# A change to a kernel

A Trainium2 kernel in raw Bass. Each change is traced through the code before it is run; then its result is given, and at the end why.

## The inputs

From the reference program:

~~~python
kernel_name = 'mk_gnn_preln_d1_gnn_r8_25a263'
_drawn_inputs = setup_inputs
def setup_inputs(seed: int=0):
    np.random.seed(seed)
    _w = jnp.asarray
    def _rec_inputs():
        import jax
        import jax.numpy as jnp
        _gk = jax.random.key(seed)
        x = -0.0001006 + 1 * jax.random.normal(jax.random.fold_in(_gk, 1), (6250, 96), jnp.float32)
        _s = jax.random.randint(jax.random.fold_in(_gk, 2), (100000,), 0, 6250, jnp.int32)
        _d = jax.random.randint(jax.random.fold_in(_gk, 3), (100000,), 0, 6250, jnp.int32)
        _loop = jnp.arange(6250, dtype=jnp.int32)
        src = jnp.concatenate([_s, _d, _loop])
        dst = jnp.concatenate([_d, _s, _loop])
        _o = jnp.argsort(dst, stable=True)
        src = src[_o]
        dst = dst[_o]
        edge_attr_96 = -4.21973e-05 + 0.999841 * jax.random.normal(jax.random.fold_in(_gk, 12), (206250, 96), jnp.float32)
        return (x, src, dst, edge_attr_96)
    x, src, dst, edge_attr_96 = _rec_inputs()
    def _L0_gnn_setup():
        import jax, jax.numpy as jnp
        import numpy as np
        N_NODES = 6250
        N_EDGES = 100000
        EMB = 96
        HID = 2 * EMB
        key = jax.random.key(seed)
        ks = jax.random.split(key, 8)
        h = jax.random.normal(ks[0], (N_NODES, EMB), dtype=jnp.float32)
        edge_attr = jax.random.normal(ks[1], (N_EDGES, EMB), dtype=jnp.float32)
        src = jax.random.randint(ks[2], (N_EDGES,), 0, N_NODES, dtype=jnp.int32)
        dst = jax.random.randint(ks[3], (N_EDGES,), 0, N_NODES, dtype=jnp.int32)
        W1 = jax.random.normal(ks[4], (EMB, HID), dtype=jnp.float32) * (1.0 / np.sqrt(EMB))
        b1 = jnp.zeros((HID,), dtype=jnp.float32)
        W2 = jax.random.normal(ks[5], (HID, EMB), dtype=jnp.float32) * (1.0 / np.sqrt(HID))
        b2 = jnp.zeros((EMB,), dtype=jnp.float32)
        eps = jnp.zeros((1,), dtype=jnp.float32)
        return {'h': h, 'edge_attr': edge_attr, 'src': src, 'dst': dst, 'W1': W1, 'b1': b1, 'W2': W2, 'b2': b2, 'eps': eps}
    _L0_gnn_all = _L0_gnn_setup()
    _L0_gnn_in = {k: v for k, v in _L0_gnn_all.items() if k in ('W1', 'b1', 'W2', 'b2', 'eps')}
    del _L0_gnn_all
    return {'x': x, 'src': src, 'dst': dst, 'edge_attr_96': edge_attr_96, 'L0_gnn_W1': _L0_gnn_in['W1'], 'L0_gnn_b1': _L0_gnn_in['b1'], 'L0_gnn_W2': _L0_gnn_in['W2'], 'L0_gnn_b2': _L0_gnn_in['b2'], 'L0_gnn_eps': _L0_gnn_in['eps']}
def setup_inputs(seed=0):
    import zlib
    import numpy as np
    out = dict(_drawn_inputs(seed))
    spreads = {'L0_gnn_b1': (0.0, 0.8), 'L0_gnn_b2': (0.0, 0.8)}
    factors = {}
    for name, (base, spread) in spreads.items():
        noise = np.random.default_rng([zlib.crc32(name.encode()), seed]).standard_normal(out[name].shape)
        drawn = base * np.exp(spread * noise) if base else spread * noise
        out[name] = jnp.asarray(drawn.astype(out[name].dtype))
    for name, factor in factors.items():
        out[name] = (out[name] * factor).astype(out[name].dtype)
    return out
~~~

## The kernel

This version passes the check below. Parts that the changes do not touch are left out, as marked.

~~~python
from contextlib import ExitStack
import concourse.bass as bass
from concourse import mybir
F32 = mybir.dt.float32
I32 = mybir.dt.int32
F16 = mybir.dt.float16
ALU = mybir.AluOpType
ACT = mybir.ActivationFunctionType
AX_X = mybir.AxisListType.X
P = 128
STEP = 32
TILE_NODES = 2
TPB = P // TILE_NODES
CHUNK = 16
CHUNKS = TPB // CHUNK
OCT = 8
OCTS = TPB // OCT
GROUP = 32
GROUPS = P // GROUP
GT = 10
TURN = 3
OBS = 4
WINS = 3
WINDOW = P // STEP
# ... lines 25 to 35 stand in the diff
def build(nc, x, src, dst, edge, w1, b1, w2, b2, eps, out):
    N, C = x.shape
    E = src.shape[0]
    H = w1.shape[1] // C
    NT = -(-N // P)
    NM = NT - GATHERED
    NLAST = N - (NT - 1) * P
    ZW = NT * TILE_NODES
    SAMPLES = -(-E // STEP)
    PAIRS = -(-NT // 2)
    MPAIRS = -(-NM // 2)
    GE = P * GT
    ELAST = E - GE
# ... lines 49 to 55 stand in the diff
    DREST = E - DP * DW
    assert 0 < DREST < DW and DW % STEP == 0 and P * DK >= SAMPLES + WINDOW
    LASTROW = SAMPLES
# ... lines 59 to 65 stand in the diff
        def pb(name, shape, dt=F32):
            return ctx.enter_context(nc.psum_tensor(name, shape, dt))
        def sem(name):
            return ctx.enter_context(nc.semaphore(name))
        keys_dram = nc.dram_tensor("packed_keys", [P * DK, STEP * 2], I32).ap()
        h_dram = nc.dram_tensor("h_rows", [NT * P, C], F32).ap()
        x_sb = sb("x_sb", [P, NT, C])
# ... lines 73 to 75 left out
        edge_home = sb("edges", [P, TURN, GROUPS, GT, C])
        edges = [edge_home[:, k, :, :, :] for k in range(TURN)]
        dst_sb = [sb(f"dst{k}", [P, GROUPS, GT], I32) for k in range(TURN)]
        gather_home = sb("gathered_edges", [P, 2, GROUPS, GT, C])
        gathered = [gather_home[:, k, :, :, :] for k in range(2)]
        gather_dst = [sb(f"gather_dst{k}", [P, GROUPS, GT], I32) for k in range(2)]
        gather_src = [sb(f"gather_src{k}", [P, GROUPS, GT], I32) for k in range(2)]
        z_home = sb("z", [P, CHUNKS, CHUNK, ZW], F16)
        lo_home = sb("lo_hot", [P, CHUNKS, CHUNK, P], F16)
        z = [z_home[:, k, :, :] for k in range(CHUNKS)]
        lo_hot = [lo_home[:, k, :, :] for k in range(CHUNKS)]
        hot = [sb(f"hot{k}", [P, GROUPS * GT, GROUP]) for k in range(3)]
        rel = [sb(f"rel{k}", [P, GROUPS, GT]) for k in range(3)]
# ... lines 89 to 93 left out
        scratch = [gathered[k].rearrange("p g t c -> p (g t c)").bitcast(I32) for k in range(2)]
        D = scratch[0][:, 0:DW + 1]
        S = scratch[1][:, 0:DW]
        steps = scratch[1][0:DP + 1, 0:DW]
        S_lo = scratch[1][:, DW:2 * DW]
        early = hot[2][:, :, :].rearrange("p t w -> p (t w)")
        bn = early[:, 0:6 * NT].rearrange("p (t s) -> p t s", s=6)
        picked = early[:, 6 * NT:6 * NT + 2 * GCOLS].rearrange("p (a q k) -> p a q k", a=2, k=2 * GROUPS)
# ... lines 102 to 130 left out
        xat = sb("xat", [P, GROUPS])
        xthr = sb("xthr", [P, GROUPS])
        xmask = sb("xmask", [P, GROUPS, GT])
        place_i = sb("place_i", [P, GT], I32)
        place = sb("place", [P, GT])
# ... lines 136 to 138 left out
        z_marks_i = sb("z_marks_i", [P, ZW], I32)
        z_marks = sb("z_marks", [P, ZW], F16)
        diff_i = sb("diff_i", [P, P], I32)
        ident = sb("ident", [P, P])
# ... lines 143 to 148 left out
        w1_sb = sb("w1_sb", [C, H, C])
        w2_sb = sb("w2_sb", [C, H, C])
        b1_sb = sb("b1_sb", [C, H])
        b2_sb = sb("b2_sb", [P, C])
        eps_sb = sb("eps_sb", [P, 1])
        agg = sb("agg", [P, 2 * C])
        aggT = sb("aggT", [C, P])
        hid = sb("hid", [C, H, P])
        ob = [sb(f"ob{k}", [P, C]) for k in range(OBS)]
        gather_agg = sb("gather_agg", [P, C])
        gather_aggT = sb("gather_aggT", [C, P])
        gather_hid = sb("gather_hid", [C, H, P])
        gather_ob = sb("gather_ob", [P, C])
# ... lines 162 to 164 left out
        agg_ps = [pb(f"agg_ps{k}", [P, 512]) for k in range(2)]
        mlp_ps = pb("mlp_ps", [P, 512])
        key_ps = pb("key_ps", [P, 512])
# ... lines 168 to 189 left out
        keep_ready = sem("keep_ready")
# ... lines 191 to 211 left out
        key_read = sem("key_read")
        z_ready = sem("z_ready")
        oct_done = sem("oct_done")
        oct_read = sem("oct_read")
# ... lines 216 to 219 left out
        edges_done = sem("edges_done")
        agg_done = sem("agg_done")
        sums_ready = sem("sums_ready")
        aggT_done = sem("aggT_done")
        aggT_ready = sem("aggT_ready")
        hid_done = sem("hid_done")
        hid_ready = sem("hid_ready")
        out_done = sem("out_done")
        out_ready = sem("out_ready")
# ... lines 229 to 231 left out
        gather_done = [sem(f"gather_done{k}") for k in range(2)]
        gather_rel = sem("gather_rel")
        gather_hot = sem("gather_hot")
        gather_summed = sem("gather_summed")
        gather_agg_read = sem("gather_agg_read")
        gather_aggT_done = sem("gather_aggT_done")
        gather_aggT_ready = sem("gather_aggT_ready")
        gather_hid_done = sem("gather_hid_done")
        gather_hid_ready = sem("gather_hid_ready")
        gather_out_done = sem("gather_out_done")
        gather_out_ready = sem("gather_out_ready")
# ... lines 243 to 260 left out
        g_aggT = sem("g_aggT_ready")
        g_hid_done = sem("g_hid_done")
        g_hid = sem("g_hid_ready")
        g_out_done = sem("g_out_done")
        g_out_ready = sem("g_out_ready")
        g_stored = sem("g_out_stored")
        ROWS = [slice(0, HALF), slice(HALF, NT)]
        def all_stored(engine):
            for k in range(OBS):
                engine.wait_ge(out_stored[k], 16 * len(range(k, NM, OBS)))
# ... lines 271 to 276 stand in the diff
        @block.sync
        def _(sp):
            sp.wait_ge(d_clear, 1)
            sp.dma_start(D[0:DP, :], bass.AP(dst.tensor, 0, [[DW, DP], [1, DW + 1]])).then_inc(d_in, 16)
            sp.dma_start(D[DP:DP + 1, 0:DREST], dst[DP * DW:E].rearrange("(o k) -> o k", o=1)).then_inc(d_in, 16)
# ... lines 282 to 284 left out
            sp.dma_start(x_sb[:, 0:HALF, :], x[0:HALF * P, :].rearrange("(t p) c -> p t c", p=P)).then_inc(x_in[0], 16)
            sp.dma_start(x_sb[:, HALF:NT - 1, :], x[HALF * P:(NT - 1) * P, :].rearrange("(t p) c -> p t c", p=P)).then_inc(x_in[1], 16)
            sp.wait_ge(x_clear, 1)
            sp.dma_start(x_sb[0:NLAST, NT - 1, :], x[(NT - 1) * P:N, :]).then_inc(x_in[1], 16)
# ... lines 289 to 291 left out
            with nc.allow_non_contiguous_dma(reason="bias of 192 values to columns"):
                sp.dma_start(b1_sb[:, :], b1.rearrange("(j c) -> c j", c=C)).then_inc(w_in, 16)
            sp.dma_start(w1_sb[:, :, :], w1.rearrange("k (j c) -> k j c", c=C)).then_inc(w_in, 16)
            sp.dma_start(w2_sb[:, :, :], w2.rearrange("(j k) c -> k j c", k=C)).then_inc(w_in, 16)
            sp.dma_start(b2_sb[:, :], b2.partition_broadcast(P)).then_inc(w_in, 16)
            sp.dma_start(eps_sb[:, :], eps.partition_broadcast(P)).then_inc(w_in, 16)
            def load(b):
                k = b % TURN
                for g in range(GROUPS):
                    e0 = sp.value_load(e_tab[0:1, b * GROUPS + g:b * GROUPS + g + 1], min_val=0, max_val=ELAST)
                    sp.dma_start(dst_sb[k][:, g, :], dst[bass.ds(e0, GE)].rearrange("(p t) -> p t", t=GT)).then_inc(ids_in[k], 16)
                    sp.dma_start(edge_rows(b)[:, g, :, :], edge[bass.ds(e0, GE), :].rearrange("(p t) c -> p t c", t=GT)).then_inc(edges_in[k], 16)
            def load_gathered(j):
                k = j % 2
                for g in range(GROUPS):
                    at = (NM + j) * GROUPS + g
                    e0 = sp.value_load(e_tab[0:1, at:at + 1], min_val=0, max_val=ELAST)
                    sp.dma_start(gather_src[k][:, g, :], src[bass.ds(e0, GE)].rearrange("(p t) -> p t", t=GT)).then_inc(gather_in[k], 16)
                    sp.dma_start(gathered[k][:, g, :, :], edge[bass.ds(e0, GE), :].rearrange("(p t) c -> p t c", t=GT)).then_inc(gather_in[k], 16)
                    sp.dma_start(gather_dst[k][:, g, :], dst[bass.ds(e0, GE)].rearrange("(p t) -> p t", t=GT)).then_inc(gather_ids_in[k], 16)
            def store(b):
                rows = min(P, N - b * P)
                sp.wait_ge(out_ready, b + 1)
                sp.dma_start(out[b * P:b * P + rows, :], ob[b % OBS][0:rows, :]).then_inc(out_stored[b % OBS], 16)
            def store_gathered(j):
                b = NM + j
                rows = min(P, N - b * P)
                sp.wait_ge(gather_out_ready, j + 1)
                sp.dma_start(out[b * P:b * P + rows, :], gather_ob[0:rows, :]).then_inc(gather_stored, 16)
# ... lines 321 to 333 left out
            for b in range(TURN, NM):
                sp.wait_ge(edges_done, b - TURN + 1)
# ... lines 336 to 338 left out
                if attached(b - TURN - 1) is not None and attached(b - TURN - 1) + 2 < GATHERED:
                    j = attached(b - TURN - 1)
                    sp.wait_ge(gather_summed, j + 1)
# ... lines 342 to 344 left out
                if attached(b - STORE_LAG) is not None:
                    store_gathered(attached(b - STORE_LAG))
            for b in range(NM - STORE_LAG, NM + 1):
                if attached(b) is not None and b >= NM - 1:
                    store_gathered(attached(b))
# ... lines 350 to 357 left out
            at = sp.alloc_register("edge_row")
# ... lines 359 to 365 left out
            def general_block(b, rows):
                with sp.Fori(0, passes) as r:
                    n = sp.snap(total_passes, min_val=0, max_val=NT * MAXR)
                    reached(g_edges_done, n)
                    for g in range(GROUPS):
# ... lines 371 to 374 left out
                        sp.dma_start(dst_sb[0][:, g, :], dst[bass.ds(e1, GE)].rearrange("(p t) -> p t", t=GT)).then_inc(g_ids_in, 16)
                        sp.dma_start(edges[0][:, g, :, :], edge[bass.ds(e1, GE), :].rearrange("(p t) c -> p t c", t=GT)).then_inc(g_edges_in, 16)
# ... lines 377 to 385 left out
        def _(pool):
            nc.gpsimd.iota(iota_i[:, :], [[1, P]], base=0, channel_multiplier=0).then_inc(iotas, 1)
            nc.gpsimd.iota(diff_i[:, :], [[1, P]], base=0, channel_multiplier=-1).then_inc(iotas, 1)
            nc.gpsimd.iota(z_marks_i[:, :], [[1, NT], [SPREAD, TILE_NODES]], base=0, channel_multiplier=0).then_inc(iotas, 1)
            nc.gpsimd.iota(base_i[:, :], [[SPREAD * TILE_NODES * P, PAIRS]], base=0, channel_multiplier=SPREAD * TILE_NODES).then_inc(iotas, 1)
            nc.gpsimd.iota(gbase_i[:, :], [[GROUP, GCOLS]], base=0, channel_multiplier=0).then_inc(iotas, 1)
            nc.gpsimd.iota(place_i[:, :], [[1, GT]], base=0, channel_multiplier=GT).then_inc(iotas, 1)
# ... lines 393 to 412 left out
            nc.gpsimd.tensor_scalar(eps_sb[:, :], eps_sb[:, :], 1.0, None, ALU.add).then_inc(eps_ready, 1)
            for k in range(2):
                pool.wait_ge(h_ready, k + 1)
                nc.gpsimd.tensor_tensor(x_sb[:, ROWS[k], :], x_sb[:, ROWS[k], :],
                                        b2_sb[:, :].rearrange("p (o c) -> p o c", o=1).broadcast_to([P, ROWS[k].stop - ROWS[k].start, C]),
                                        ALU.add).then_inc(bias_added, 1)
            fetched = WINS
            pool.wait_ge(h_stored, 32)
            for j in range(GATHERED):
                k = j % 2
                pool.wait_ge(gather_in[k], (j // 2 + 1) * (2 * 16 * GROUPS))
                for g in range(GROUPS):
                    for t in range(GT):
# ... lines 426 to 428 left out
                        nc.gpsimd.indirect_dma_start(
                            out=gathered[k][:, g, t, :], out_offset=None, in_=h_dram,
                            in_offset=bass.IndirectOffsetOnAxis(ap=gather_src[k][:, g, t:t + 1], axis=0),
                            compute_op=ALU.add).then_inc(gather_done[k], 16)
# ... lines 433 to 444 left out
            def general_block(b):
# ... lines 446 to 448 left out
                with pool.Fori(0, passes) as r:
# ... lines 450 to 452 left out
                    nc.gpsimd.tensor_scalar(xrow[:, :], xrow[:, :], 4.0, float(LASTROW), ALU.add, ALU.min).then_inc(g_row, 1)
# ... lines 454 to 459 left out
                    nc.gpsimd.tensor_scalar(keyT[0][:, :], win[0][:, :, 0], base[:, q:q + 1], 1.0 / SPREAD, ALU.subtract, ALU.mult).then_inc(g_keys, 1)
# ... lines 461 to 466 left out
        def _(v):
# ... lines 468 to 474 left out
            nc.vector.memset(x_sb[:, NT - 1, :], 0.0).then_inc(x_clear, 1)
# ... lines 476 to 489 left out
            def moments(t0, t1):
                for t in range(t0, t1):
                    last = nc.vector.bn_stats(bn[:, t, :], x_sb[:, t, :])
                return last
            def variance(k):
# ... lines 495 to 502 left out
                nc.vector.tensor_scalar(spread, spread, 1.0 / C, 1e-5, ALU.mult, ALU.add).then_inc(var_ready, 1)
# ... lines 504 to 526 left out
            nc.vector.tensor_copy(hist[:, :], key_ps[:, 0:PAIRS]).then_inc(hist_ready, 1)
            nc.vector.scalar_tensor_tensor(packed[:, :, 0], D[:, 0:DW], float(SPREAD), packed[:, :, 0], ALU.mult, ALU.add).then_inc(words_ready, 1)
            v.wait_ge(total_done, 1)
            nc.vector.tensor_copy(total, key_ps[0:PAIRS, P:2 * P]).then_inc(total_ready, 1)
# ... lines 531 to 550 left out
            nc.vector.tensor_copy(reach_row[:, :], key_ps[0:1, 2 * P:3 * P]).then_inc(spread_read, 1)
            normal(0)
            def pick(q):
# ... lines 554 to 556 left out
                nc.vector.tensor_scalar(keyT[q % 2][:, :], win[q % WINS][:, :, 0], base[:, q:q + 1], 1.0 / SPREAD, ALU.subtract, ALU.mult).then_inc(keys_ready, 1)
# ... lines 558 to 562 left out
            def passes_needed():
# ... lines 564 to 571 left out
                chain(nc.vector.tensor_scalar(need_i[:, 1:2], need[:, 1:2], float(GT * P // STEP) - 31.0, 31.0, ALU.subtract, ALU.max))
                nc.vector.tensor_scalar(need_i[:, 0:1], need_i[:, 0:1], 2, None, ALU.logical_shift_right)
                chain(nc.vector.tensor_scalar(need_i[:, 1:2], need_i[:, 1:2], 5, None, ALU.logical_shift_right))
                nc.vector.tensor_scalar(need[:, 3:4], keep[0:1, 0:1], -float(MAXR - 1), float(MAXR), ALU.mult, ALU.add)
                chain(nc.vector.tensor_copy(need[:, 0:2], need_i[:, 0:2]))
                chain(nc.vector.tensor_scalar(need[:, 0:1], need[:, 0:1], 1.0, 1.0, ALU.add, ALU.max))
# ... lines 578 to 580 left out
            def residual(k):
                v.wait_ge(eps_ready, 1)
                v.wait_ge(bias_added, k + 1)
                nc.vector.scalar_tensor_tensor(x_sb[:, ROWS[k], :], h_sb[:, ROWS[k], :], eps_sb[:, 0:1], x_sb[:, ROWS[k], :],
                                               ALU.mult, ALU.add).then_inc(res_ready, 1)
# ... lines 586 to 589 left out
            def keep_sorted():
                v.wait_ge(falls_done, 1)
                nc.vector.tensor_scalar(keep[:, :], mlp_ps[:, 2 * PAIRS:2 * PAIRS + 1], 0.0, None, ALU.is_equal).then_inc(keep_ready, 1)
            def relative(ids, at, buf, done, value):
                nc.vector.tensor_tensor(rel[buf][:, :, :], ids[:, :, :],
                                        gbase[:, at].rearrange("p (g o) -> p g o", o=1).broadcast_to([P, GROUPS, GT]),
                                        ALU.subtract).then_inc(done, 1)
                v.wait_ge(done, value)
            def compare(buf):
                return nc.vector.tensor_tensor(
                    hot[buf][:, :, :],
                    iota_w[:, :].rearrange("p (o w) -> p o w", o=1).broadcast_to([P, GROUPS * GT, GROUP]),
                    rel[buf][:, :, :].rearrange("p g (t o) -> p (g t) o", o=1).broadcast_to([P, GROUPS * GT, GROUP]), ALU.is_equal)
            def edge_hots(b):
                v.wait_ge(ids_in[b % TURN], (b // TURN + 1) * (16 * GROUPS))
                if b >= 2:
                    v.wait_ge(edges_done, b - 1)
                relative(dst_sb[b % TURN], slice(b * GROUPS, (b + 1) * GROUPS), b % 2, rel_ready, b + 1)
                compare(b % 2).then_inc(hot_ready, 1)
            def chunk(b, c):
                at = TPB * (b % 2) + CHUNK * c
                if b >= 1:
                    v.wait_ge(oct_done, b * OCTS + (2 * c + 2 - OCTS))
                one_hots(z[c], key2[b // 2 % 2][:, 0, at:at + CHUNK, :], z_marks, CHUNK, ZW)
                one_hots(lo_hot[c], key2[b // 2 % 2][:, 1, at:at + CHUNK, :], iota_z, CHUNK, P).then_inc(z_ready, 1)
            def finish(b):
                v.wait_ge(out_done, b + 1)
                if b >= OBS:
                    v.wait_ge(out_stored[b % OBS], 16 * (b // OBS))
                nc.vector.tensor_tensor(ob[b % OBS][:, :], x_sb[:, b, :], mlp_ps[:, OUT_AT:OUT_AT + C], ALU.add).then_inc(out_ready, 1)
            def gathered_hots(j):
                v.wait_ge(gather_ids_in[j % 2], (j // 2 + 1) * (16 * GROUPS))
                if j >= 1:
                    v.wait_ge(gather_summed, j)
                relative(gather_dst[j % 2], slice((NM + j) * GROUPS, (NM + j + 1) * GROUPS), 2, gather_rel, j + 1)
                compare(2).then_inc(gather_hot, 1)
            def finish_gathered(j):
# ... lines 627 to 633 stand in the diff
                    low_part(0)
                    residual(0)
                    low_part(1)
                    residual(1)
                v.wait_ge(key_read, b // 2 + 1)
                edge_hots(b)
# ... lines 640 to 667 stand in the diff
            v.reg_mov(total_passes, 0)
            value = v.alloc_register("vector_wait_value")
            def reached(signal, count):
                v.reg_mov(value, count)
                v.wait_ge(need_ready, 1)
                v.wait_ge(signal, value)
            REL_OPS = 4
            def general_block(b):
                groups = bass.ds(b * GROUPS, GROUPS)
                reached(g_edges_done, v.snap(total_passes, min_val=0, max_val=NT * MAXR))
                nc.vector.tensor_scalar(xat[:, :], e_raw[:, groups], float(ELAST + GE), None, ALU.subtract)
                with v.Fori(0, passes):
                    n = v.snap(total_passes, min_val=0, max_val=NT * MAXR)
                    reached(g_edges_done, n)
                    reached(g_ids_in, (n + 1) * (16 * GROUPS))
                    relative(dst_sb[0], groups, 0, g_rel, n * REL_OPS + 1)
                    nc.vector.tensor_scalar(xat[:, :], xat[:, :], float(GE), None, ALU.add).then_inc(g_rel, 1)
                    v.wait_ge(g_rel, n * REL_OPS + 2)
                    nc.vector.tensor_tensor(xmask[:, :, :],
                                            place[:, :].rearrange("p (o t) -> p o t", o=1).broadcast_to([P, GROUPS, GT]),
                                            xat[:, :].rearrange("p (g o) -> p g o", o=1).broadcast_to([P, GROUPS, GT]),
                                            ALU.is_lt).then_inc(g_rel, 1)
                    v.wait_ge(g_rel, n * REL_OPS + 3)
                    nc.vector.scalar_tensor_tensor(rel[0][:, :, :], xmask[:, :, :], 1e6, rel[0][:, :, :],
                                                   ALU.mult, ALU.add).then_inc(g_rel, 1)
# ... lines 693 to 695 left out
                    v.wait_ge(g_oct_done, n * OCTS)
                    for c in range(CHUNKS):
                        one_hots(z[c], key2[0][:, 0, CHUNK * c:CHUNK * (c + 1), :], z_marks, CHUNK, ZW)
# ... lines 699 to 701 left out
                reached(g_out_done, b + 1)
                nc.vector.tensor_tensor(ob[0][:, :], x_sb[:, bass.ds(b, 1), :].rearrange("p o c -> p (o c)"),
                                        mlp_ps[:, OUT_AT:OUT_AT + C], ALU.add).then_inc(g_out_ready, 1)
# ... lines 705 to 709 left out
        def _(act):
            def copy_keys(out, first, tiles):
                return nc.scalar.activation(
                    out[:, :, 0:tiles, :],
                    key_ps[:, 0:2 * P].rearrange("p (a t o) -> p a t o", a=2, o=1)[:, :, first:first + tiles, :].broadcast_to([P, 2, tiles, 2]),
                    ACT.Copy)
            def next_keys(q):
                act.wait_ge(turned, q + 1)
                if q >= 2:
                    act.wait_ge(z_ready, (2 * q - 2) * CHUNKS)
                copy_keys(key2[q % 2], 0, 2 * TPB).then_inc(key_read, 1)
            def read_octet(k, o):
                return nc.scalar.activation(
                    adj[k][:, :, 2 * OCT * o:2 * OCT * (o + 1)].rearrange("p h (t q) -> p t h q", q=2),
                    oct_ps[:, o % 2, :].rearrange("p (t w) -> p t w", w=P)[:, :, 0:ZW].rearrange("p t (h q) -> p t h q", q=2),
                    ACT.Copy, scale=1.0 / SCALE)
            def take_sums(k):
# ... lines 727 to 737 stand in the diff
            for k in range(2):
                act.wait_ge(var_ready, k + 1)
                nc.scalar.activation(rstd[:, ROWS[k]], stat[:, 2, ROWS[k]], ACT.Sqrt).then_inc(std_ready, 1)
                act.wait_ge(norm_ready, k + 1)
                for t in range(ROWS[k].start, ROWS[k].stop):
                    if t == KEYS_AFTER:
                        next_keys(0)
                    last = nc.scalar.activation(h_sb[:, t, :], x_sb[:, t, :], ACT.Relu, bias=shift[:, t:t + 1], scale=rstd[:, t:t + 1])
                last.then_inc(h_ready, 1)
# ... lines 747 to 780 stand in the diff
            act.reg_mov(total_passes, 0)
            def general_block(b, half):
                with act.Fori(0, passes):
                    n = act.snap(total_passes, min_val=0, max_val=NT * MAXR)
                    act.wait_ge(g_turned, n + 1)
                    act.wait_ge(g_z, n * CHUNKS)
                    copy_keys(key2[0], TPB * half, TPB).then_inc(g_key_read, 1)
                    act.wait_ge(g_slots_done, n)
                    for o in range(OCTS):
                        act.wait_ge(g_oct_done, n * OCTS + (o + 1))
                        read_octet(0, o).then_inc(g_oct_read, 1)
                    act.reg_add(total_passes, total_passes, 1)
# ... lines 793 to 801 stand in the diff
                    general_block(q * 2, 0)
                    general_block(q * 2 + 1, 1)
                general_block(NT - 1, 0)
        @block.tensor
        def _(pe):
            pe.wait_ge(consts, 1)
            pe.wait_ge(sample_hot, 1)
            for k in range(DK):
                last = nc.tensor.matmul(key_ps[:, 0:PAIRS], slo[:, k, :], shi[:, k, 0:PAIRS], start=(k == 0), stop=(k == DK - 1))
            last.then_inc(hist_done, 1)
            pe.wait_ge(hist_ready, 1)
            nc.tensor.matmul(key_ps[0:PAIRS, P:2 * P], hist[:, :], ones[:, :], start=True, stop=True).then_inc(total_done, 1)
            pe.wait_ge(total_ready, 1)
            for a, tri in ((0, below), (1, upto)):
                nc.tensor.matmul(mlp_ps[:, PAIRS * a:PAIRS * (a + 1)], tri, hist[:, :], start=True, stop=False)
                last = nc.tensor.matmul(mlp_ps[:, PAIRS * a:PAIRS * (a + 1)], total, below[0:PAIRS, 0:PAIRS], start=False, stop=True)
            last.then_inc(cnt_done, 1)
# ... lines 819 to 821 left out
            nc.tensor.transpose(key_ps[0:1, 2 * P:3 * P], reach1[:, :], ident[:, :]).then_inc(spread_done, 1)
            def turn_keys(k, w):
                nc.tensor.transpose(key_ps[:, 0:P], keyT[k][:, :], ident[:, :])
                return nc.tensor.transpose(key_ps[:, P:2 * P], win[w][:, :, 1].bitcast(F32), ident[:, :])
            def octet(o):
                for t in range(OCT):
                    at = OCT * (o % 2) + t
                    last = nc.tensor.matmul(oct_ps[:, o % 2, P * t:P * t + ZW], lo_hot[o // 2][:, at, :], z[o // 2][:, at, :], start=True, stop=True)
                return last
            def sum_edges(rows, hots, sums, fresh):
                for t in range(GT):
                    for g in range(GROUPS):
                        last = nc.tensor.matmul(sums[GROUP * g:GROUP * (g + 1), :], hots[:, g * GT + t, :], rows[:, g, t, :],
                                                start=fresh and t == 0, stop=False, skip_group_check=True)
                return last
            def sum_slots(buf, h0, h1):
                for h in range(h0, h1):
                    last = nc.tensor.matmul(agg_ps[buf][:, 0:2 * C], adj[buf][:, h, :], hl[:, h, :], start=False, stop=(h == NT - 1),
# ... lines 840 to 856 stand in the diff
                if q >= 1:
                    pe.wait_ge(key_read, q)
                turn_keys(q % 2, q % WINS).then_inc(turned, 1)
# ... lines 860 to 917 stand in the diff
                            pe.wait_ge(oct_read, b * OCTS)
                            if behind is not None:
                                pe.wait_ge(gather_agg_read, behind + 1)
                        last = sum_slots((b - 1) % 2, SLOT_CUTS[o], SLOT_CUTS[o + 1])
                        if SLOT_CUTS[o + 1] == NT:
                            last.then_inc(agg_done, 1)
# ... lines 924 to 929 stand in the diff
            total_passes = pe.alloc_register("tensor_passes")
            pe.reg_mov(total_passes, 0)
            def general_block(b):
                pe.wait_ge(g_sums, b)
                nc.tensor.matmul(agg_ps[0][:, 0:2 * C], zeros[:, :], hl[:, 0, :], start=True, stop=False, skip_group_check=True)
                with pe.Fori(0, passes):
# ... lines 936 to 939 left out
                    pe.wait_ge(g_edges_in, (n + 1) * (16 * GROUPS))
                    pe.wait_ge(g_hot, n + 1)
                    sum_edges(edges[0], hot[0], agg_ps[0][:, 0:C], False).then_inc(g_edges_done, 1)
                    for o in range(OCTS):
                        if o % 2 == 0:
                            pe.wait_ge(g_z, n * CHUNKS + (o // 2 + 1))
                        pe.wait_ge(g_oct_read, n * OCTS + o)
                        octet(o).then_inc(g_oct_done, 1)
                    pe.wait_ge(g_oct_read, (n + 1) * OCTS)
                    sum_slots(0, 0, NT).then_inc(g_slots_done, 1)
                    pe.reg_add(total_passes, total_passes, 1)
# ... lines 951 to 959 stand in the diff
                    general_block(b)
_INS = ["x", "src", "dst", "edge_attr_96", "L0_gnn_W1", "L0_gnn_b1", "L0_gnn_W2", "L0_gnn_b2", "L0_gnn_eps"]
def kernel(**inputs):
    import numpy as np
# ... lines 964 to 975 left out
~~~

## The check

Each version is built for the chip and then run in the instruction-level simulator with its race detector on. The run must end, and the outputs must be finite and agree with the reference within bounds. A version can fail by a data race, a semaphore race, a deadlock, NaN or inf, wrong values, a read of memory that it has not written, or a refusal by the build. The simulator fills memory that was never written with NaN and refuses most reads of bytes that still belong to an earlier tile.

## Change 1, to the kernel above

~~~diff
--- before.py
+++ after.py
@@ -25,11 +25,13 @@
 SPREAD = 64
 SCALE = 4096.0
 EDGES_AFTER = 2
+RELU_AFTER = 4
 SLOTS_AFTER = (10, 2, 0, 6, 10, 8, 0, 13)
 SLOTS_FIRST = 0
-GATHERED = 5
-ATTACHED = (10, 18, 26, 36, 44)
-FETCH_EVERY = 9
+GATHERED = 4
+ATTACHED = (14, 24, 34, 42)
+TAIL_CUTS = (8, 18, 34)
+FETCH_EVERY = 7
 FETCH_FIRST = 5
 STORE_LAG = 7
 KEYS_AFTER = 16
@@ -49,7 +51,7 @@
     GCOLS = PAIRS * 2 * GROUPS
     SLOT_CUTS = [sum(SLOTS_AFTER[:o]) for o in range(OCTS + 1)]
     assert SLOT_CUTS[OCTS] == NT
-    assert ZW % 2 == 0 and NT <= SPREAD and len(ATTACHED) == GATHERED and not any(a % 2 for a in ATTACHED) and ATTACHED[-1] <= NM
+    assert ZW % 2 == 0 and NT <= SPREAD and len(ATTACHED) == GATHERED and not any(a % 2 for a in ATTACHED) and ATTACHED[-1] <= NM - 3
     DP = 126
     DW = 1632
     DK = DW // STEP
@@ -59,7 +61,9 @@
     MAXR = -(-SAMPLES // 4) + 1
     HALF = 24
     FAR = 32767
-    OUT_AT = 3 * P
+    OUT_AT = P
+    GATHERED_OUT_AT = 2 * P
+    TURN_AT = 2 * P
     with ExitStack() as ctx:
         def sb(name, shape, dt=F32):
             return ctx.enter_context(nc.sbuf_tensor(name, shape, dt))
@@ -271,6 +275,8 @@
             engine.wait_ge(gather_stored, 16 * GATHERED)
         def attached(b):
             return ATTACHED.index(b) if b in ATTACHED else None
+        def gathered_buffer(j):
+            return j % 2
         def edge_rows(b):
             return gathered[1] if b == 1 else edges[b % TURN]
         block = ctx.enter_context(nc.Block())
@@ -627,7 +633,7 @@
                 v.wait_ge(gather_out_done, j + 1)
                 if j >= 1:
                     v.wait_ge(gather_stored, 16 * j)
-                nc.vector.tensor_tensor(gather_ob[:, :], x_sb[:, NM + j, :], key_ps[:, OUT_AT:OUT_AT + C], ALU.add).then_inc(gather_out_ready, 1)
+                nc.vector.tensor_tensor(gather_ob[:, :], x_sb[:, NM + j, :], mlp_ps[:, GATHERED_OUT_AT:GATHERED_OUT_AT + C], ALU.add).then_inc(gather_out_ready, 1)
             for b in range(NM):
                 if b == 1:
                     count_falls()
@@ -640,28 +646,23 @@
                 if attached(b) is not None:
                     gathered_hots(attached(b))
                 chunk(b, 0)
-                if attached(b - 2) is not None:
-                    finish_gathered(attached(b - 2))
                 if b == 1:
                     keep_sorted()
                 if b % 2 == 0 and b // 2 + 1 < MPAIRS:
                     pick(b // 2 + 1)
-                for c in range(1, CHUNKS):
+                chunk(b, 1)
+                if b >= 4:
+                    finish(b - 4)
+                if attached(b - 3) is not None:
+                    finish_gathered(attached(b - 3))
+                for c in range(2, CHUNKS):
                     chunk(b, c)
-                if b >= 3:
-                    finish(b - 3)
-            if attached(NM) is not None:
-                gathered_hots(attached(NM))
             passes_needed()
-            finish(NM - 3)
-            for b in range(NM - 2, NM + 1):
-                if attached(b) is not None and b < NM:
-                    finish_gathered(attached(b))
-                if b < NM - 1:
-                    finish(b)
-            if attached(NM) is not None:
-                finish_gathered(attached(NM))
-            finish(NM - 1)
+            finish(NM - 4)
+            if attached(NM - 3) is not None:
+                finish_gathered(attached(NM - 3))
+            for b in range(NM - 3, NM):
+                finish(b)
             v.wait_ge(need_ready, 1)
             passes = v.value_load(need_i[0:1, 3:4], min_val=1, max_val=MAXR)
             total_passes = v.alloc_register("vector_passes")
@@ -727,11 +728,11 @@
                 return nc.scalar.activation(agg[:, :], agg_ps[k][:, 0:2 * C], ACT.Copy)
             def take_gathered_sums(k):
                 return nc.scalar.activation(gather_agg[:, :], agg_ps[k][:, 2 * C:3 * C], ACT.Copy)
-            def take_turned(to, bank):
-                return nc.scalar.activation(to[:, :], bank[0:C, 0:P], ACT.Copy)
-            def relu(to, bank):
+            def take_turned(to, at):
+                return nc.scalar.activation(to[:, :], key_ps[0:C, at:at + P], ACT.Copy)
+            def relu(to, at):
                 for j in range(H):
-                    last = nc.scalar.activation(to[:, j, :], bank[0:C, P * (1 + j):P * (2 + j)], ACT.Relu, bias=b1_sb[:, j:j + 1])
+                    last = nc.scalar.activation(to[0:C, j, :], key_ps[0:C, at + P * j:at + P * (j + 1)], ACT.Relu, bias=b1_sb[:, j:j + 1])
                 return last
             act.wait_ge(split_ready, 1)
             nc.scalar.activation(packed[:, :, 1].bitcast(F32), S_lo, ACT.Copy).then_inc(lows_ready, 1)
@@ -747,34 +748,47 @@
                 act.wait_ge(h_ready, k + 1)
                 nc.scalar.activation(hl[:, ROWS[k], 0:C], h_sb[:, ROWS[k], :], ACT.Copy, scale=SCALE).then_inc(high_ready, 1)
             act.wait_ge(w_in, 16 * 5)
-            for b in range(NM + 2):
+            def next_sums(n):
+                act.wait_ge(agg_done, n + 1)
+                if n >= 1:
+                    act.wait_ge(aggT_done, n)
+                take_sums(n % 2).then_inc(sums_ready, 1)
+            def next_turned(n):
+                act.wait_ge(aggT_done, n + 1)
+                take_turned(aggT, TURN_AT).then_inc(aggT_ready, 1)
+            def next_relu(n):
+                act.wait_ge(hid_done, n + 1)
+                if n >= 1:
+                    act.wait_ge(out_done, n)
+                relu(hid, TURN_AT).then_inc(hid_ready, 1)
+            for b in range(NM):
                 here, behind = attached(b), attached(b - 1)
+                if b >= 2:
+                    next_sums(b - 2)
                 for o in range(OCTS):
-                    if o == 0 and b >= 2:
-                        act.wait_ge(agg_done, b - 1)
-                        if b >= 3:
-                            act.wait_ge(aggT_done, b - 2)
-                        take_sums(b % 2).then_inc(sums_ready, 1)
-                    if b < NM:
-                        act.wait_ge(oct_done, b * OCTS + (o + 1))
-                        read_octet(b % 2, o).then_inc(oct_read, 1)
-                    if o == 1 and behind is not None:
-                        act.wait_ge(gather_hid_done, behind + 1)
-                        relu(gather_hid, key_ps).then_inc(gather_hid_ready, 1)
-                    if o == 2 and b >= 2:
-                        act.wait_ge(aggT_done, b - 1)
-                        take_turned(aggT, mlp_ps).then_inc(aggT_ready, 1)
-                    if o == 3 and b % 2 == 0 and b // 2 + 1 < MPAIRS:
-                        next_keys(b // 2 + 1)
-                    if o == 4 and b >= 2:
-                        act.wait_ge(hid_done, b - 1)
-                        relu(hid, mlp_ps).then_inc(hid_ready, 1)
-                    if o == 4 and here is not None:
-                        act.wait_ge(gather_summed, here + 1)
-                        take_gathered_sums(b % 2).then_inc(gather_agg_read, 1)
-                    if o == 6 and here is not None:
-                        act.wait_ge(gather_aggT_done, here + 1)
-                        take_turned(gather_aggT, key_ps).then_inc(gather_aggT_ready, 1)
+                    act.wait_ge(oct_done, b * OCTS + (o + 1))
+                    read_octet(b % 2, o).then_inc(oct_read, 1)
+                    if o == EDGES_AFTER:
+                        if b % 2 == 0 and b // 2 + 1 < MPAIRS:
+                            next_keys(b // 2 + 1)
+                        if behind is not None:
+                            act.wait_ge(gather_aggT_done, behind + 1)
+                            take_turned(gather_aggT, 0).then_inc(gather_aggT_ready, 1)
+                        if b >= 2:
+                            next_turned(b - 2)
+                    if o == RELU_AFTER:
+                        if b >= 2:
+                            next_relu(b - 2)
+                        if behind is not None:
+                            act.wait_ge(gather_hid_done, behind + 1)
+                            relu(gather_hid, 0).then_inc(gather_hid_ready, 1)
+                        if here is not None:
+                            act.wait_ge(gather_summed, here + 1)
+                            take_gathered_sums(b % 2).then_inc(gather_agg_read, 1)
+            for n in range(NM - 2, NM):
+                next_sums(n)
+                next_turned(n)
+                next_relu(n)
             act.wait_ge(need_ready, 1)
             passes = act.value_load(need_i[0:1, 3:4], min_val=1, max_val=MAXR)
             total_passes = act.alloc_register("scalar_passes")
@@ -793,9 +807,9 @@
                 act.wait_ge(g_slots_done, act.snap(total_passes, min_val=0, max_val=NT * MAXR))
                 take_sums(0).then_inc(g_sums, 1)
                 act.wait_ge(g_aggT_done, b + 1)
-                take_turned(aggT, mlp_ps).then_inc(g_aggT, 1)
+                take_turned(aggT, TURN_AT).then_inc(g_aggT, 1)
                 act.wait_ge(g_hid_done, b + 1)
-                relu(hid, mlp_ps).then_inc(g_hid, 1)
+                relu(hid, TURN_AT).then_inc(g_hid, 1)
             with act.If(passes > 1):
                 all_stored(act)
                 with act.Fori(0, PAIRS - 1) as q:
@@ -840,17 +854,17 @@
                                             skip_group_check=True)
                 return last
             def turn_both():
-                nc.tensor.matmul(mlp_ps[0:C, 0:P], agg[:, 0:C], ident[:, :], start=True, stop=False)
-                return nc.tensor.matmul(mlp_ps[0:C, 0:P], agg[:, C:2 * C], ident[:, :], start=False, stop=True)
-            def turn_sums(sums, bank):
-                return nc.tensor.transpose(bank[0:C, 0:P], sums[:, :], ident[:, :])
-            def hidden(turned_sums, bank):
+                nc.tensor.matmul(key_ps[0:C, TURN_AT:TURN_AT + P], agg[:, 0:C], ident[:, :], start=True, stop=False)
+                return nc.tensor.matmul(key_ps[0:C, TURN_AT:TURN_AT + P], agg[:, C:2 * C], ident[:, :], start=False, stop=True)
+            def turn_gathered():
+                return nc.tensor.transpose(key_ps[0:C, 0:P], gather_agg[:, :], ident[:, :])
+            def hidden(turned_sums, at):
                 for j in range(H):
-                    last = nc.tensor.matmul(bank[0:C, P * (1 + j):P * (2 + j)], w1_sb[:, j, :], turned_sums[:, :], start=True, stop=True)
+                    last = nc.tensor.matmul(key_ps[0:C, at + P * j:at + P * (j + 1)], w1_sb[:, j, :], turned_sums[:, :], start=True, stop=True)
                 return last
-            def project(hidden_values, bank):
+            def project(hidden_values, at):
                 for j in range(H):
-                    last = nc.tensor.matmul(bank[:, OUT_AT:OUT_AT + C], hidden_values[:, j, :], w2_sb[:, j, :], start=(j == 0), stop=(j == H - 1))
+                    last = nc.tensor.matmul(mlp_ps[:, at:at + C], hidden_values[:, j, :], w2_sb[:, j, :], start=(j == 0), stop=(j == H - 1))
                 return last
             def next_keys(q):
                 pe.wait_ge(keys_ready, q + 1)
@@ -860,58 +874,69 @@
             pe.wait_ge(spread_read, 1)
             next_keys(0)
             pe.wait_ge(w_in, 16 * 5)
-            for b in range(NM + 2):
+            def next_turn(n):
+                pe.wait_ge(sums_ready, n + 1)
+                if n >= 1:
+                    pe.wait_ge(hid_ready, n)
+                turn_both().then_inc(aggT_done, 1)
+            def next_hidden(n):
+                pe.wait_ge(aggT_ready, n + 1)
+                hidden(aggT, TURN_AT).then_inc(hid_done, 1)
+            def output_free(n):
+                if n >= 1:
+                    pe.wait_ge(out_ready, n)
+                else:
+                    pe.wait_ge(keep_ready, 1)
+            def next_project(n):
+                pe.wait_ge(hid_ready, n + 1)
+                output_free(n)
+                if attached(n) is not None:
+                    pe.wait_ge(gather_out_ready, attached(n) + 1)
+                project(hid, OUT_AT).then_inc(out_done, 1)
+            for b in range(NM):
                 here, behind = attached(b), attached(b - 1)
                 for o in range(OCTS):
-                    if b < NM:
-                        if o % 2 == 0:
-                            pe.wait_ge(z_ready, b * CHUNKS + (o // 2 + 1))
-                        if b >= 1 or o >= 2:
-                            pe.wait_ge(oct_read, b * OCTS + (o - 1))
-                        octet(o).then_inc(oct_done, 1)
-                    if o == 1 and b >= 2:
-                        pe.wait_ge(sums_ready, b - 1)
+                    if o % 2 == 0:
+                        pe.wait_ge(z_ready, b * CHUNKS + (o // 2 + 1))
+                    if b >= 1 or o >= 2:
+                        pe.wait_ge(oct_read, b * OCTS + (o - 1))
+                    octet(o).then_inc(oct_done, 1)
+                    if o == EDGES_AFTER:
                         if b >= 3:
-                            pe.wait_ge(out_ready, b - 2)
-                        else:
-                            pe.wait_ge(keep_ready, 1)
-                        turn_both().then_inc(aggT_done, 1)
-                    if o == 2 and b % 2 == 0 and b // 2 + 1 < MPAIRS:
+                            pe.wait_ge(hid_ready, b - 2)
                         if attached(b - 2) is not None:
-                            pe.wait_ge(gather_out_ready, attached(b - 2) + 1)
-                        next_keys(b // 2 + 1)
-                    if o == EDGES_AFTER and b < NM:
+                            pe.wait_ge(gather_hid_ready, attached(b - 2) + 1)
+                        if b % 2 == 0 and b // 2 + 1 < MPAIRS:
+                            next_keys(b // 2 + 1)
+                        if behind is not None:
+                            pe.wait_ge(gather_agg_read, behind + 1)
+                            turn_gathered().then_inc(gather_aggT_done, 1)
+                        if b >= 2:
+                            next_turn(b - 2)
                         pe.wait_ge(hot_ready, b + 1)
                         pe.wait_ge(edges_in[b % TURN], (b // TURN + 1) * (16 * GROUPS))
+                        sum_edges(edge_rows(b), hot[b % 2], agg_ps[b % 2][:, 0:C], True).then_inc(edges_done, 1)
+                        if here is not None:
+                            k = gathered_buffer(here)
+                            pe.wait_ge(gather_hot, here + 1)
+                            pe.wait_ge(gather_done[k], (here // 2 + 1) * (16 * GROUPS * GT))
+                            if here >= 1:
+                                pe.wait_ge(gather_agg_read, here)
+                            sum_edges(gathered[k], hot[2], agg_ps[b % 2][:, 2 * C:3 * C], False).then_inc(gather_summed, 1)
+                        if b % 2 == 0 and b // 2 + 1 < MPAIRS:
+                            pe.wait_ge(key_read, b // 2 + 2)
+                        if behind is not None:
+                            pe.wait_ge(aggT_ready, b - 1)
+                            pe.wait_ge(gather_aggT_ready, behind + 1)
+                            hidden(gather_aggT, 0).then_inc(gather_hid_done, 1)
                         if b >= 2:
-                            pe.wait_ge(sums_ready, b - 1)
-                        sum_edges(edge_rows(b), hot[b % 2], agg_ps[b % 2][:, 0:C], True).then_inc(edges_done, 1)
-                    if o == EDGES_AFTER and here is not None:
-                        pe.wait_ge(gather_hot, here + 1)
-                        pe.wait_ge(gather_done[here % 2], (here // 2 + 1) * (16 * GROUPS * GT))
-                        if here >= 1:
-                            pe.wait_ge(gather_agg_read, here)
-                        if b == NM:
-                            pe.wait_ge(sums_ready, b - 1)
-                        sum_edges(gathered[here % 2], hot[2], agg_ps[b % 2][:, 2 * C:3 * C], b == NM).then_inc(gather_summed, 1)
-                    if o == 3 and b >= 2:
-                        pe.wait_ge(aggT_ready, b - 1)
-                        hidden(aggT, mlp_ps).then_inc(hid_done, 1)
-                    if o == 3 and behind is not None:
-                        pe.wait_ge(gather_hid_ready, behind + 1)
-                        project(gather_hid, key_ps).then_inc(gather_out_done, 1)
-                    if o == 5 and here is not None:
-                        pe.wait_ge(gather_agg_read, here + 1)
-                        if b // 2 + 1 < MPAIRS:
-                            pe.wait_ge(key_read, b // 2 + 2)
-                        turn_sums(gather_agg, key_ps).then_inc(gather_aggT_done, 1)
-                    if o == 6 and b >= 2:
-                        pe.wait_ge(hid_ready, b - 1)
-                        project(hid, mlp_ps).then_inc(out_done, 1)
-                    if o == 7 and here is not None:
-                        pe.wait_ge(gather_aggT_ready, here + 1)
-                        hidden(gather_aggT, key_ps).then_inc(gather_hid_done, 1)
-                    if 1 <= b <= NM and SLOTS_AFTER[o]:
+                            next_hidden(b - 2)
+                        if attached(b - 2) is not None:
+                            output_free(b - 3)
+                            project(gather_hid, GATHERED_OUT_AT).then_inc(gather_out_done, 1)
+                        if b >= 3:
+                            next_project(b - 3)
+                    if b >= 1 and SLOTS_AFTER[o]:
                         if o == SLOTS_FIRST:
                             if b == 1:
                                 pe.wait_ge(hl_ready, 2)
@@ -924,6 +949,18 @@
                 if b == 0:
                     pe.wait_ge(falls_ready, 1)
                     nc.tensor.matmul(mlp_ps[:, 2 * PAIRS:2 * PAIRS + 1], ones[0:DP + 1, :], falls[:, :], start=True, stop=True).then_inc(falls_done, 1)
+            pe.wait_ge(oct_read, NM * OCTS)
+            sum_slots((NM - 1) % 2, 0, TAIL_CUTS[0])
+            next_turn(NM - 2)
+            sum_slots((NM - 1) % 2, TAIL_CUTS[0], TAIL_CUTS[1])
+            next_hidden(NM - 2)
+            next_project(NM - 3)
+            sum_slots((NM - 1) % 2, TAIL_CUTS[1], TAIL_CUTS[2])
+            next_project(NM - 2)
+            sum_slots((NM - 1) % 2, TAIL_CUTS[2], NT).then_inc(agg_done, 1)
+            next_turn(NM - 1)
+            next_hidden(NM - 1)
+            next_project(NM - 1)
             pe.wait_ge(need_ready, 1)
             pe.wait_ge(g_start, 1)
             passes = pe.value_load(need_i[0:1, 3:4], min_val=1, max_val=MAXR)
@@ -951,9 +988,9 @@
                 pe.wait_ge(g_sums, b + 1)
                 turn_both().then_inc(g_aggT_done, 1)
                 pe.wait_ge(g_aggT, b + 1)
-                hidden(aggT, mlp_ps).then_inc(g_hid_done, 1)
+                hidden(aggT, TURN_AT).then_inc(g_hid_done, 1)
                 pe.wait_ge(g_hid, b + 1)
-                project(hid, mlp_ps).then_inc(g_out_done, 1)
+                project(hid, OUT_AT).then_inc(g_out_done, 1)
             with pe.If(passes > 1):
                 all_stored(pe)
                 with pe.Fori(0, NT) as b:
~~~

### Trace

1. Hunks in order.
- Constants: `RELU_AFTER = 4`, `GATHERED` 5→4, `ATTACHED = (14, 24, 34, 42)`, `TAIL_CUTS`, `FETCH_EVERY` 7.
- Assert: `ATTACHED[-1] <= NM - 3`.
- Offsets: `OUT_AT` = 128, `GATHERED_OUT_AT` = 256 (mlp_ps), `TURN_AT` = 256 (key_ps).
- `gathered_buffer(j) = j % 2`.
- `finish_gathered` reads `mlp_ps[:, 256:352]`.
- Vector loop: `finish(b-4)`, `finish_gathered` at `b-3`, both after `chunk(b, 1)`; new tail.
- Scalar helpers: `take_turned` and `relu` read key_ps.
- Scalar loop over `NM` blocks plus tail; general block offsets.
- Tensor helpers: turn and hidden write key_ps, project writes mlp_ps.
- Tensor loop: MLP stages gathered at `o == 2`; new tail; general block offsets.

2. Shapes. NT = 49, NM = 45, MPAIRS = 23, OCTS = 8, CHUNKS = 4, H = 2, C = 96. The assert gives 42 <= 42. key_ps columns: keys 0:256, turn 256:384, hidden 256:512, gathered turn 0:128, gathered hidden 0:256; 512 is the bank's end. mlp_ps: 128:224 and 256:352, clear of `2*PAIRS` = 50. PE writes only PSUM, ACT and DVE read PSUM, so the operands are legal.

3. The Trainium skill, "PSUM — Partial Sum Buffer", states that two engines on one bank and quadrant collide even at disjoint columns. key_ps now carries keys and both MLPs, so every PE write must be ordered against every ACT read. PE order at `o == 2` of block b: keys turn (even b), `turn_gathered` (b = a+1), `next_turn(b-2)`, `sum_edges`, hidden gathered, `next_hidden(b-2)`, projects. ACT order: `next_sums(b-2)`, octet reads 0..2, `next_keys`, gathered `take_turned`, `next_turned(b-2)`, octet reads 3, 4, `next_relu(b-2)`, gathered `relu`, `take_gathered_sums`.

4. Are earlier-block relus over before the block's first key_ps write? `pe.wait_ge(hid_ready, b - 2)` covers relu(b-3), whose increment sits on its last activation. For b = a+2, `gather_hid_ready >= j+1` covers the gathered relu of block a+1. Those two waits close it.

5. Even b, say b = 2: PE issues `turn_keys(...).then_inc(turned, 1)` into 0:256, then `next_turn(0)`, which waits only `sums_ready >= 1` and writes `key_ps[0:96, 256:384]`. ACT's `next_keys(1)` waits `turned >= 2`, and for q >= 2 `z_ready >= (2q-2)*4`, then reads `key_ps[:, 0:256]`. Is the copy ordered against `turn_both`? PE's wait `key_read >= b // 2 + 2` comes only after `sum_edges`, after `turn_both`. In block 2 ACT waits on `aggT_done` only in `next_turned`, after the copy. One ACT instruction precedes the copy: `read_octet(0, 2)`, waiting `oct_done >= 19`, which octet 2 raises before the transposes. Nothing links the copy to `aggT_done`. `sums_ready >= 1` was raised at the head of ACT's block 2, and `hid_ready >= n` is already met in later blocks. So `turn_both` starts right behind the transpose that raises `turned`, while ACT begins reading the same bank on quadrants 0–2. In the passing code `turn_both` wrote mlp_ps, so this pair is new. The columns are disjoint (0:256 against 256:384), but the bank and partitions are shared, and no semaphore orders the two in either direction. This recurs at every even b from 2 to 42.

6. Odd b = a+1, say 15: `turn_gathered().then_inc(gather_aggT_done)` writes 0:128, then `next_turn(13)` writes 256:384. ACT waits `gather_aggT_done >= 1` and reads `key_ps[0:96, 0:128]`, again with no wait on `aggT_done >= 14` before it. The same unordered pair as step 5.

7. Hidden stage at b = 15. `hidden(gather_aggT, 0)` waits `aggT_ready >= 14` (take of n = 13) and `gather_aggT_ready`, so both ACT reads are over. `next_hidden(13)` follows. ACT `next_relu(13)` waits `hid_done >= 14`, raised after both hidden stages; the Trainium skill, "TensorE: Matmul & The Clock Gate", states that matmuls complete in program order, so the gathered relu is also behind all writes. At even b, `key_read >= b//2+2` and `aggT_ready >= b-1` precede `next_hidden`. This stage is ordered.

8. mlp_ps, PE against DVE. `next_project(n)` waits `out_ready >= n`, the end of `finish(n-1)`. At b = 16 (a = 14): `output_free(13)` waits `out_ready >= 13`, the gathered project writes 256:352, then `next_project(13)` writes 128:224. DVE in block 17 runs `finish(13)` (waits `out_done >= 14`) before `finish_gathered(0)`, so both reads follow both projects. `next_project(14)` at b = 17 waits `gather_out_ready >= 1`. Its `start=True` clears bits only, after each group has closed. For n = 0, `keep_ready` covers `keep_sorted`. Ordered throughout.

9. SBUF reuse. `hid`: `next_relu(n)` waits `out_done >= n`. `agg`: `next_sums(n)` waits `aggT_done >= n`. `aggT`: take(n) follows turn(n), which waited `hid_ready >= n`, itself behind hidden(n-1). `gather_hid` and `gather_aggT` are reused at least eight blocks later, behind main-chain waits. The removed `sums_ready >= b-1` before `sum_edges` is carried by `next_turn(b-2)`, just ahead of it. The wait on `gather_hid_ready` at the top of `o == 2` covers the gathered project.

10. agg_ps at b = a. The gathered `sum_edges` (start False) follows the fresh `sum_edges` whose start cleared the bank's bits, so it overwrites. `take_gathered_sums` waits `gather_summed`; the next write of that bank, `sum_slots` in block a+1, waits `gather_agg_read >= behind + 1` on a printed line. Closed there.

11. Deadlock? PE at `o == 2` of block b needs `out_ready >= b-3`, from `finish(b-4)`, which DVE issues after `chunk(b, 1)`; that needs `oct_done >= 8b-4` and `out_done >= b-3`, both from block b-1. Octets 0..2 need only chunks 0 and 1. ACT `next_relu(b-2)` needs `hid_done` and `out_done >= b-2`, both raised at PE `o == 2`; PE's octet 6 waits on reads before that relu. Tail at b = 44: loop gives hidden(42), project(41), gathered project for a = 42. PE then turns 43 (needs `hid_ready >= 43`, from ACT block 44), hidden(43), project(42) waiting `out_ready >= 42` and `gather_out_ready >= 4`; DVE's tail gives `finish(41)`, `finish_gathered(3)` after `out_done >= 42`. `agg_done` reaches 45 at the tail's last `sum_slots`. The SP store loop and the pool fetch loop with `FETCH_EVERY` are partly left out. SP printed lines: `store_gathered(j)` at b = a+7 needs `gather_out_ready` from DVE block a+3; a = 42 in the tail loop depends on lines left out. No cycle appears in the printed lines.

12. General block. Turn, take, hidden, relu, project are chained by `g_sums`, `g_aggT_done`, `g_aggT`, `g_hid_done`, `g_hid`; the key-turn waits there are left out, and the branch runs only when `passes > 1`.

13. Weighing. Counts, offsets and the tails are consistent, and no deadlock shows. The one fault found is steps 5 and 6: a PE write and an ACT read of key_ps, same bank and quadrants, unordered on every schedule, first at b = 2. The bytes do not overlap, so it is caught only as a bank conflict, which the check counts as a data race. The forecast is a data race at `turn_both` against `copy_keys` in block 2.

Verdict before the run: it fails with a data race (chance of passing: 17 in 100).

### Result

The version failed with a data race.

~~~text
PsumBankConflict: PSUM bank conflict (core 0): Activation READ(key_ps) and the earlier PE WRITE(key_ps) both use PSUM bank 7, partitions 0-31, and nothing orders them: the earlier instruction is PE instruction #361 and engine Activation is only synchronized with PE instructions through #359.
Prior Instruction I-10195 :  PE Matmult out=[dt.float32@key_ps_set+256:[[512, 96], [1, 128]]] in=[dt.float32@ident_set:[[128, 128], [1, 128]], dt.float32@agg_set+96:[[192, 128], [1, 96]]] start_tensor_calc=False stop_tensor_calc=True tile_size=(128, 128) tile_position=(0, 0)  update:S[aggT_done]++1
Current Instruction I-8397 : ACT Activation wait:S[z_ready]>=8 out=[dt.float16@key0_set:[[512, 128], [1, 512]]] in=[dt.float32@key_ps_set:[[512, 128], [1, 256], [0, 2]], 0, 1, 0] func=ActivationFunctionType.Copy  update:S[key_read]++1
~~~

## Trying a fix

Steps 5 and 6 found it: PE #361 is `turn_both`'s second matmul, #359 the key transpose raising `turned`, and the ACT read of bank 7 is `copy_keys`. Waiting for `aggT_done` ahead of ACT's `o == EDGES_AFTER` reads covers both the key copy and the gathered `take_turned`.

~~~diff
--- before.py
+++ after.py
@@ -770,4 +770,6 @@
                     read_octet(b % 2, o).then_inc(oct_read, 1)
                     if o == EDGES_AFTER:
+                        if b >= 2:
+                            act.wait_ge(aggT_done, b - 1)
                         if b % 2 == 0 and b // 2 + 1 < MPAIRS:
                             next_keys(b // 2 + 1)
~~~

`aggT_done >= b - 1` puts every transpose of the stage before ACT's reads; the following hidden matmuls already wait for `key_read`, `gather_aggT_ready` and `aggT_ready`. No cycle arises: `next_turn(b-2)` needs `sums_ready` from the head of ACT's block b and an earlier relu. The remaining risk is left-out code, above all the store of the gathered block attached at 42, which the printed tail condition skips and a left-out line likely handles. A pass is expected. Chance of passing: 84 in 100.

The patched version passed the check.

The pass bears out the cause, in the simulator only; the version was not run on a chip. The patch cures the fault: ScalarE's key copy and gathered `take_turned` now follow `turn_both`. The one hunk serves both pairs, so neither was tested alone. The forecast's "a left-out line likely handles" was a guess at code not shown; the patch rests on printed lines.

## Why change 1 failed

The rule is from the Trainium skill, "PSUM — Partial Sum Buffer": two engines on one bank and quadrant at the same time collide even at disjoint columns, so a read must be ordered, before or after, against each write of the same bank and quadrant by another engine. On a chip, overlap would mean status 1004 and wrong data for the reader (not run on a chip). Before the change `turn_both` wrote mlp_ps, a different bank from the one that `copy_keys` reads.

The trace in hindsight. The trace's verdict was right, and step 5 decided it, naming the pair and block 2. One clause there is false: "ACT's `next_keys(1)` waits `turned >= 2`". At b = 2 the call is `next_keys(b // 2 + 1)` = `next_keys(2)`, which waits `turned >= 3` and `z_ready >= 8`. The pair named is unaffected.

Step 6's second fault is real by the code but was not reported or run alone; in the patched version the added wait precedes that read too. Steps 11 and 12 rested partly on left-out lines. The patched version's pass settles step 11's doubt for the simulator only. It does not settle step 12's, since nothing shown says that the `passes > 1` branch ran.

To carry over. When a change moves a matmul output into a PSUM bank that another engine reads, check that each read of that bank is ordered, before or after, against every PE write to the quadrants it reads, not just behind the write that produced its own columns; disjoint columns in one bank and quadrant still collide.
